# A change to a kernel

A Trainium2 kernel in raw Bass for eight cores. Each change is traced through the code before it is run; then its result is given, and at the end why.

## The inputs

From the reference program:

~~~python
kernel_name = 'mk_adaln_d1_jaxref_2048_9f650e'
def setup_inputs(seed: int = 0):
    np.random.seed(seed)
    _w = jnp.asarray
    def _L0_attn_setup():
        import jax, jax.numpy as jnp
        import numpy as np
        DIM = 2048
        SEGMENT_LEN = 128
        HEADS = 32
        DIM_HEAD = 64
        P = 16
        SCALE = 1.0 / np.sqrt(DIM_HEAD)
        key = jax.random.key(seed)
        ks = jax.random.split(key, 4)
        seq = jax.random.normal(ks[0], (2, 8192, DIM), dtype=jnp.float32)
        w_norm = jnp.ones((DIM,), dtype=jnp.float32)
        w_qkv = jax.random.normal(ks[1], (DIM, 3 * HEADS * DIM_HEAD), dtype=jnp.float32) * 0.02
        w_out = jax.random.normal(ks[2], (HEADS * DIM_HEAD, DIM), dtype=jnp.float32) * 0.02
        pm = jax.random.normal(ks[3], (2, HEADS, P, DIM_HEAD), dtype=jnp.float32) * 0.02
        return {'seq': seq, 'w_norm': w_norm, 'w_qkv': w_qkv, 'w_out': w_out, 'pm': pm}
    _L0_attn_in = _L0_attn_setup()
    def _L0_ffn_setup():
        import jax, jax.numpy as jnp
        import numpy as np
        DIM = 2048
        HID = 5632
        ZERO_POINT = 128.0
        def _qlinear(x, wq, scale):
            W = (wq.astype(jnp.float32) - ZERO_POINT) * scale[:, None]
            return jnp.einsum('bsd,hd->bsh', x, W)
        key = jax.random.key(seed)
        ks = jax.random.split(key, 7)
        B, S = (4, 2048)
        sg = jax.random.uniform(ks[1], (HID,)) * (0.02 / np.sqrt(DIM)) + 0.0001
        su = jax.random.uniform(ks[3], (HID,)) * (0.02 / np.sqrt(DIM)) + 0.0001
        sd = jax.random.uniform(ks[5], (DIM,)) * (0.02 / np.sqrt(HID)) + 0.0001
        return {'x': jax.random.normal(ks[0], (B, S, DIM), dtype=jnp.float32), 'wq_gate': jax.random.randint(ks[2], (HID, DIM), 0, 256, dtype=jnp.int32), 's_gate': sg, 'wq_up': jax.random.randint(ks[4], (HID, DIM), 0, 256, dtype=jnp.int32), 's_up': su, 'wq_down': jax.random.randint(ks[6], (DIM, HID), 0, 256, dtype=jnp.int32), 's_down': sd}
    _L0_ffn_in = _L0_ffn_setup()
    _L0_c = _w((lambda *s: np.random.randn(*s).astype(np.float32) * 0.05)(2, 2048))
    _L0_wmod = _w((lambda *s: np.random.randn(*s).astype(np.float32) * 0.05)(2048, 6 * 2048) * (2048 ** -0.5))
    _d = {
        "L0_attn_seq": _L0_attn_in["seq"],
        "L0_attn_w_norm": _L0_attn_in["w_norm"],
        "L0_attn_w_qkv": _L0_attn_in["w_qkv"],
        "L0_attn_w_out": _L0_attn_in["w_out"],
        "L0_attn_pm": _L0_attn_in["pm"],
        "L0_ffn_wq_gate": _L0_ffn_in["wq_gate"],
        "L0_ffn_s_gate": _L0_ffn_in["s_gate"],
        "L0_ffn_wq_up": _L0_ffn_in["wq_up"],
        "L0_ffn_s_up": _L0_ffn_in["s_up"],
        "L0_ffn_wq_down": _L0_ffn_in["wq_down"],
        "L0_ffn_s_down": _L0_ffn_in["s_down"],
        "L0_c": _L0_c,
        "L0_wmod": _L0_wmod,
    }
    _x0 = _d["L0_attn_seq"]
    _d["L0_attn_seq"] = jax.random.normal(jax.random.fold_in(jax.random.key(seed), 1), (2, 8192, 2048), dtype=_x0.dtype)
    del _x0
    return _d
~~~

## The kernel

This version passes the check below. Parts that the changes do not touch are left out, as marked.

~~~python
import numpy as np
import concourse.bass as bass
import concourse.mybir as mybir
from contextlib import ExitStack
from concourse.bass_utils import run_bass_kernel_spmd
F32 = mybir.dt.float32
BF16 = mybir.dt.bfloat16
F32R = mybir.dt.float32r
I32 = mybir.dt.int32
AF = mybir.ActivationFunctionType
ALU = mybir.AluOpType
AX = mybir.AxisListType
D = 2048
TCORE = 2048
# ... lines 15 to 18 left out
FC = 16
HC = 44
NG = 4
GT = 512
# ... lines 23 to 28 left out
INV_D = 1.0 / D
SPLIT = 64.0
XT = 0
CA, SA = 8192, 16384
RA0 = 8192
XH = 24576
H2 = 24576
RL = 57344
X1 = (0, 8192, 16384, 57344)
# ... lines 38 to 43 stand in the diff
GX = 157696
GUHI, GULO = G, G + 45056
W = 163840
IS = 176128
TMP = 192512
RB = 196608
XR = 200704
CONST = 204800
TOP = 212672
# ... lines 53 to 61 left out
    def hit(self, *point, by=1):
        self.n += by
        self.points[point] = self.n
    def at(self, *point):
        return 1 if self.known is None else self.known[point]
def load_index(kind, g, i):
    first = {"w": 0, "o": 48, "gate": 64, "up": 65, "d": 152}[kind]
    step = 2 if kind in ("gate", "up") else 1
    return g * 196 + first + step * i
def program(known):
# ... lines 72 to 78 left out
    d_wout = din("wout", [4, 128, FC, 512])
    d_wmod = din("wmod", [24, 128, FC, 512])
# ... lines 81 to 95 left out
    base = nc.sbuf_base - TOP
    PB = [st.enter_context(nc.psum_tensor("pb%d" % i, [128, 512], F32)).ap()
# ... lines 98 to 103 left out
    mm, dv, ac, pl = signal("mm"), signal("dv"), signal("ac"), signal("pl")
# ... lines 105 to 118 left out
    ost = [signal("ost%d" % i) for i in range(2)]
# ... lines 120 to 125 left out
    def vb(off, *shape):
        n = int(np.prod(shape))
        ap = A[:, off // 4: off // 4 + n // 2].bitcast(BF16)
        if len(shape) == 2:
            ap = ap.rearrange("p (a b) -> p a b", b=shape[1])
        return ap
    def f32r(name, off, *shape):
        n = int(np.prod(shape))
        ap = nc.alloc_sbuf_tensor_at(name, [128, n], F32R, offset=base + off).ap()
# ... lines 135 to 146 stand in the diff
    vt = [vf(VT + i * 2048, GT) for i in range(2)]
    vbt = [vf(VB + i * 4096, WIN, 128) for i in range(2)]
    sm = [vf(SM + i * 2560, WIN, KEYS) for i in range(2)]
    pt = [vf(PT + i * 4096, WIN, 128) for i in range(2)]
    x1t = [vf(o, D) for o in X1]
    ca1b, sab = vf(CA, D), vf(SA, D)
    xf = [vf(o, D) for o in (XT, 98304, 106496, 114688)]
    tmps = nc.alloc_sbuf_tensor_at("tmps", [128, 1024], F32, offset=base + TMP).ap()
    tmp = [tmps[:, i * 512:(i + 1) * 512] for i in range(2)]
    xn = vf(RA1 + 8192, D)
    xr = [vf(XR + i * 2048, 512) for i in range(2)]
    z3 = [vf(AO + 24576 + i * 2048, 512) for i in range(4)]
    stage_f = [vf(IS + i * 8192, D) for i in range(2)]
# ... lines 160 to 162 left out
    wmodt = [vf(RL + i * 4096, 2, 512) for i in range(4)]
    mrow = [A[0:1, (RB + i * 2048) // 4: (RB + i * 2048) // 4 + 512] for i in range(2)]
    ident = vf(CONST + C_ID, 128)
    identb = vb(CONST + C_IDB, 128)
    mask = vb(CONST + C_MASK, 4 * KEYS)
# ... lines 168 to 180 left out
    sume = vf(CONST + C_STAT + 640, WIN)
    zt = vf(CONST + C_ZT, 512)
    ztrow = A[0:1, (CONST + C_ZT) // 4: (CONST + C_ZT) // 4 + 512]
    sdrow = A[0:1, (CONST + C_SD) // 4: (CONST + C_SD) // 4 + 512]
    t_wn, t_sg, t_su, t_c = (A[0:n, (TMP + i * 512) // 4: (TMP + i * 512) // 4 + 128]
                             for i, n in enumerate((16, HC, HC, 16)))
# ... lines 187 to 205 stand in the diff
        return ap.rearrange("p (a b) -> p a b", b=128)
    def tok(i):
        return slice(i * 128, (i + 1) * 128)
    def strip(i):
        return slice(i * 512, (i + 1) * 512)
    def in512(ap):
        return ap.rearrange("p (a b) -> p a b", b=512)
    def sync_program(s):
        for o, i in ((ident, d_id[:, :]), (t_c, d_c[:, :]), (t_wn, d_wn[:, :]),
                     (t_sg, d_sg[:, :]), (t_su, d_su[:, :]), (identb, d_idb[:, :]),
                     (mask, d_mask[:, :]), (flat(pmk), d_pmk[:, :])):
# ... lines 217 to 225 left out
        for g in range(NG):
            for m in range(48):
                if m >= 2:
                    s.wait_ge(dv.h, dv.at("b", g, 2 * m - 3))
                elif g > 0:
                    s.wait_ge(ac.h, ac.at("cd", g - 1, 42 + m))
                s.dma_start(out=stage_f[m % 2], in_=d_wqkv[(m % 3) * 16 + m // 3]) \
                    .then_inc(ld[m % 2].h, 16)
# ... lines 234 to 240 stand in the diff
                    .then_inc(ld[j % 2].h, 16)
                ld[j % 2].hit("o", g, j, by=16)
            for h in range(HC):
# ... lines 244 to 256 stand in the diff
                if k >= 2:
                    s.wait_ge(ac.h, ac.at("cd", g, k - 2))
                elif k == 1:
                    s.wait_ge(ac.h, ac.at("cu", g, HC - 1))
                else:
                    s.wait_ge(dv.h, dv.at("cg", g, HC - 1))
# ... lines 263 to 266 left out
    def pool_program(p):
        for i in range(4):
            p.dma_start(out=xf[i], in_=d_x[tok(i), :]).then_inc(xt[i].h, 16)
# ... lines 270 to 278 left out
        for i in range(2):
            p.wait_ge(ost[i].h, ost[i].at(NG - 1, 3, 2 + i))
# ... lines 281 to 320 left out
        for hc in range(16):
# ... lines 322 to 341 left out
    def pool_x(p, g, i):
        if i < 3:
            p.wait_ge(mm.h, mm.at("qkv", g, 95))
        else:
            p.wait_ge(mm.h, mm.at("out", g, 0))
        p.dma_start(out=x1t[i], in_=d_x[tok(4 * g + i), :]).then_inc(xb[i].h, 16)
# ... lines 348 to 364 left out
    def pool_out(p, g):
# ... lines 366 to 376 left out
        for i in range(4 if g < NG - 1 else 0):
            p.wait_ge(dv.h, dv.at("x1", g, 3, i))
            p.dma_start(out=d_out[tok(4 * g + i), :], in_=x1t[i]).then_inc(x1s[i].h, 16)
            x1s[i].hit(g, by=16)
    def pool_ffn(p, g):
# ... lines 382 to 386 left out
        if g < NG - 1:
            p.wait_ge(dv.h, dv.at("xn", g, 0))
            p.dma_start(out=xf[0], in_=d_x[tok(4 * g + 4), :]).then_inc(xt[0].h, 16)
# ... lines 390 to 401 left out
        for fb in range(4):
            for i in range(4):
                p.wait_ge(dv.h, dv.at("z", g, fb, i))
                p.dma_start(out=d_out[tok(4 * g + i), strip(fb)], in_=zslot(fb, i), accum_op=ALU.add) \
                    .then_inc(ost[i % 2].h, 16)
                ost[i % 2].hit(g, fb, i, by=16)
# ... lines 408 to 411 left out
    def pool_last(p, g):
        pool_gb(p, g, 0)
        pool_gb(p, g, 1)
        for fb in range(4):
            for i in range(4):
                p.wait_ge(dv.h, dv.at("z", g, fb, i))
                p.dma_start(out=d_out[tok(4 * g + i), strip(fb)], in_=x1t[i][:, strip(fb)]) \
                    .then_inc(ost[i % 2].h, 16)
                ost[i % 2].hit(g, fb, i, by=16)
            if fb < 2:
                pool_gb(p, g, fb + 2)
    def pool_xt(p, g, i):
        p.wait_ge(mm.h, mm.at("t1", g + 1, i - 1, 3))
        p.dma_start(out=xf[0], in_=d_x[tok(4 * g + 4 + i), :]).then_inc(xt[0].h, 16)
        xt[0].hit(g + 1, i, by=16)
    def tensor_program(t):
# ... lines 428 to 435 left out
        for q in range(32):
# ... lines 437 to 440 left out
            for jj in range(4):
                fc = 4 * (q % 4) + jj
                m = t.matmul(PB[4 + n % 2], sct[:, fc:fc + 1].broadcast_to((128, 128)),
                             wfront[q % 8][:, jj, :], start=(fc == 0), stop=(fc == 15))
# ... lines 445 to 454 left out
    def tensor_t1(t, g, i):
        base = (0, 4, 0, 4)[i] if g == 0 else (4, 4, 0, 0)[i]
        t.wait_ge(ac.h, ac.at("r", g, i))
        for q in range(4):
# ... lines 459 to 467 left out
            for jj in range(4):
                fc = 4 * q + jj
                m = t.matmul(PB[base + q][:, jj * 128:(jj + 1) * 128],
                             xtile(g, i)[:, fc * 128:(fc + 1) * 128], ident,
                             is_transpose=True, start=(jj == 0), stop=(jj == 3))
            m.then_inc(mm.h, 1)
            mm.hit("t1", g, i, q)
    def tensor_qkv(t, g, m):
        bank = PB[m % 2]
# ... lines 477 to 483 left out
        for half in range(2):
            n = 2 * m + half
            t.wait_ge(dv.h, dv.at("b", g, n))
            for j in range(8):
                fc = 8 * half + j
                if m == 0:
                    t.wait_ge(dv.h, dv.at("ra", g, fc))
                t.matmul(bank, wc[n % 3][:, j, :], xh[:, fc, :], start=(fc == 0), stop=False)
                i = t.matmul(bank, wb[n % 3][:, j, :], ra[half][:, j, :], start=False, stop=(fc == 15))
            i.then_inc(mm.h, 1)
            mm.hit("qkv", g, n)
    def tensor_pt(t, g, hc):
        t.wait_ge(dv.h, dv.at("pn", g, hc))
        for half in range(2):
# ... lines 498 to 501 left out
            for w in range(4):
                m = t.matmul(PB[4 + half][0:KEYS, tok(w)], sm[hc % 2][:, 4 * half + w, :], ident,
                             is_transpose=True, start=(w == 0), stop=(w == 3))
            m.then_inc(mm.h, 1)
            mm.hit("pT", g, hc, half)
    def tensor_vt(t, g, hc, half):
        if half:
            t.wait_ge(ac.h, ac.at("vb", g, hc, 0))
# ... lines 510 to 516 stand in the diff
            c = (4 * half + w) * DH
            m = t.matmul(PB[6][0:DH, tok(w)], vt[hc % 2][:, c:c + DH], ident,
                         is_transpose=True, start=(w == 0), stop=(w == 3))
        m.then_inc(mm.h, 1)
        mm.hit("vt", g, hc, half)
    def tensor_av(t, g, hc):
        t.wait_ge(ac.h, ac.at("vb", g, hc, 1))
        t.wait_ge(ac.h, ac.at("pt", g, hc, 1))
        t.wait_ge(vpm[hc % 2].h, vpm[hc % 2].at(g, hc))
        for w in range(WIN):
            for r in range(2):
                c = slice(r * DH, r * DH + DH)
# ... lines 529 to 532 left out
    def tensor_s(t, g, hc):
# ... lines 534 to 536 left out
        for half in range(2):
# ... lines 538 to 541 left out
            bank = PB[2 + half]
            t.matmul(bank[:, 0:4 * KEYS], identb, mask, start=True, stop=False)
            for w4 in range(4):
                w = 4 * half + w4
                for r in range(2):
                    c = slice(r * DH, r * DH + DH)
                    m = t.matmul(bank[c, w4 * KEYS:(w4 + 1) * KEYS], qb[hc % 2][c, w * DH:(w + 1) * DH],
# ... lines 549 to 552 left out
    def tensor_moda(t, hc):
# ... lines 554 to 556 left out
        t.matmul(PB[7][0:1, :], ones, tmp[hc % 2], start=True, stop=True).then_inc(mm.h, 1)
        mm.hit("moda", hc)
    def tensor_attn(t, g):
        for hc in range(16):
# ... lines 561 to 565 left out
                tensor_vt(t, g, hc - 1, 1)
                tensor_pt(t, g, hc - 1)
                if g == 0:
                    tensor_moda(t, hc - 1)
            tensor_qkv(t, g, 3 * hc + 2)
# ... lines 571 to 610 stand in the diff
                    t.wait_ge(cbl.h, cbl.at("all"))
                    t.matmul(PB[7][:, 0:16], t_cb, ident[0:16, 0:16], is_transpose=True,
                             start=True, stop=False)
# ... lines 614 to 643 stand in the diff
            if i == 0:
                t.wait_ge(dv.h, dv.at("x1", g, 2, q))
            else:
                t.wait_ge(ac.h, ac.at("h2h", g, i - 1, q))
            for jj in range(4):
                fc = 4 * q + jj
                m = t.matmul(PB[q][:, jj * 128:(jj + 1) * 128], xn[:, fc * 128:(fc + 1) * 128], ident,
# ... lines 651 to 663 stand in the diff
                t.wait_ge(dv.h, dv.at("x1", g, 3, 0))
# ... lines 665 to 690 stand in the diff
            fb, cq = k // 11, k % 11
            base = 4 * (fb % 2)
            t.wait_ge(ac.h, ac.at("cd", g, k))
            if fb == 0:
                t.wait_ge(dv.h, dv.at("gulo", g, 4 * cq + 3))
            for hh in range(4):
                h = 4 * cq + hh
                for tt in range(4):
# ... lines 699 to 709 left out
                    t.matmul(PB[base + tt], guhi[:, h, tok(tt)], d_slot(k)[:, hh, :],
                             start=(h == 0), stop=False)
                    m = t.matmul(PB[base + tt], gulo[:, h, tok(tt)], d_slot(k)[:, hh, :],
# ... lines 713 to 754 left out
    def scalar_sq(a, g, i):
# ... lines 756 to 759 left out
        a.activation(out=rl[:, :, tok(i)], in_=in4(xtile(g, i)), func=AF.Square,
                     accum_out=ss1[:, i:i + 1])
        a.drain()
        a.activation(out=ss1[:, i:i + 1], in_=ss1[:, i:i + 1], func=AF.Sqrt, bias=epsrms,
                     scale=INV_D).then_inc(ac.h, 1)
        ac.hit("sq", g, i)
    def scalar_std(a, g, i):
        a.wait_ge(dv.h, dv.at("var1", g, i))
        a.drain()
        a.activation(out=rs1[:, i:i + 1], in_=mv1[i][:, 1:2], func=AF.Sqrt, bias=epsln,
                     scale=1.0).then_inc(ac.h, 1)
# ... lines 771 to 776 left out
    def scalar_r1(a, g, i, q0):
        base = (0, 4, 0, 4)[i] if g == 0 else (4, 4, 0, 0)[i]
        for q in (q0, q0 + 1):
# ... lines 780 to 785 left out
            a.wait_ge(mm.h, mm.at("t1", g, i, q))
            for jj in range(4):
                fc = 4 * q + jj
                a.drain()
                a.mul(tmp[q % 2][:, tok(jj)], PB[base + q][:, tok(jj)], wnc[:, fc:fc + 1])
            a.drain()
            a.activation(out=xh[:, 4 * q:4 * q + 4, tok(i)], in_=in4(tmp[q % 2]),
                         func=AF.Copy).then_inc(ac.h, 1)
            ac.hit("r1h", g, i, q)
    def scalar_c(a, g, n):
        m = n // 2
        if n >= 3:
            a.wait_ge(mm.h, mm.at("qkv", g, n - 3))
        elif g == 0:
            a.wait_ge(mm.h, mm.at("t1", 0, 0, 3))
        elif n == 0:
            a.wait_ge(mm.h, mm.at("t1", g, 3, 3))
        else:
            a.wait_ge(mm.h, mm.at("down", g - 1, 39 + 2 * n))
        a.wait_ge(ld[m % 2].h, ld[m % 2].at("w", g, m))
        a.drain()
# ... lines 807 to 829 stand in the diff
        a.wait_ge(mm.h, mm.at("qkv", g, 6 * hc + 5))
        a.drain()
# ... lines 832 to 840 stand in the diff
        a.drain()
        a.activation(out=flat(sm[hc % 2]), in_=flat(sm[hc % 2]), func=AF.Exp).then_inc(ac.h, 1)
        ac.hit("exp", g, hc)
    def scalar_vb(a, g, hc, half):
        a.wait_ge(mm.h, mm.at("vt", g, hc, half))
        a.drain()
        a.activation(out=vbt[hc % 2][0:DH, 4 * half:4 * half + 4, :], in_=in4(PB[6][0:DH, :]),
                     func=AF.Copy).then_inc(ac.h, 1)
        ac.hit("vb", g, hc, half)
    def scalar_pt(a, g, hc):
        for half in range(2):
            a.wait_ge(mm.h, mm.at("pT", g, hc, half))
            a.drain()
            a.activation(out=pt[hc % 2][0:KEYS, 4 * half:4 * half + 4, :],
                         in_=in4(PB[4 + half][0:KEYS, :]), func=AF.Copy).then_inc(ac.h, 1)
            ac.hit("pt", g, hc, half)
    def scalar_attn(a, g):
        for hc in range(16):
# ... lines 859 to 872 left out
            a.wait_ge(mm.h, mm.at("qkv", g, 6 * hc + 3))
            a.drain()
            a.activation(out=kb[hc % 2][:, :, 0:DH],
                         in_=PB[(3 * hc + 1) % 2].rearrange("p (a b) -> p a b", b=DH),
                         func=AF.Copy).then_inc(ac.h, 1)
            ac.hit("k", g, hc)
            if hc >= 1:
                scalar_vb(a, g, hc - 1, 1)
                scalar_pt(a, g, hc - 1)
            if hc < 15:
# ... lines 883 to 903 stand in the diff
            a.wait_ge(dv.h, dv.at("cbT"))
            a.wait_ge(mm.h, mm.at("moda", 15))
        scalar_std2(a, g, 0)
        for i in range(4):
            scalar_affine(a, g, i, 0)
            scalar_h2(a, g, i, 0)
            scalar_h2(a, g, i, 1)
            scalar_affine(a, g, i, 2)
            scalar_h2(a, g, i, 2)
            if i < 3:
                scalar_std2(a, g, i + 1)
            scalar_h2(a, g, i, 3)
    def scalar_std2(a, g, i):
        a.wait_ge(dv.h, dv.at("var2", g, i))
        a.drain()
        a.activation(out=rs2[:, i:i + 1], in_=mv2[i][:, 1:2], func=AF.Sqrt, bias=epsln,
                     scale=1.0).then_inc(ac.h, 1)
        ac.hit("std2", g, i)
    def scalar_affine(a, g, i, q):
        if q >= 2:
            a.wait_ge(dv.h, dv.at("h2", g, i, q - 2))
        elif i > 0:
            a.wait_ge(dv.h, dv.at("h2", g, i - 1, q + 2))
        a.wait_ge(mm.h, mm.at("t2", g, i, q))
        for jj in range(4):
            fc = 4 * q + jj
            a.drain()
            a.activation(out=tmp[q % 2][:, tok(jj)], in_=PB[q][:, tok(jj)], func=AF.Identity,
                         scale=cbc[:, fc:fc + 1], bias=sbc[:, fc:fc + 1])
    def scalar_h2(a, g, i, q):
# ... lines 934 to 947 stand in the diff
        a.drain()
        a.activation(out=flat(up_slot(h)), in_=stage_i[1], func=AF.Identity, bias=m128,
                     scale=1.0).then_inc(ac.h, 1)
        ac.hit("cu", g, h)
    def scalar_cd(a, g, k):
# ... lines 953 to 962 left out
        a.activation(out=flat(d_slot(k)), in_=stage_i[k % 2], func=AF.Identity, bias=m128,
                     scale=1.0).then_inc(ac.h, 1)
        ac.hit("cd", g, k)
    def scalar_gu(a, g):
        for h in range(HC):
            if h >= 2:
                a.wait_ge(dv.h, dv.at("guf", g, h - 2))
            elif g > 0:
                a.wait_ge(ost[h].h, ost[h].at(g - 1, 3, 2 + h))
            a.wait_ge(mm.h, mm.at("gate", g, h))
            a.drain()
            a.activation(out=xr[h % 2], in_=PB[4 + h % 2], func=AF.Silu,
                         scale=sgc[:, h:h + 1]).then_inc(ac.h, 1)
# ... lines 976 to 985 left out
            a.activation(out=guhi[:, h, :], in_=tmp[h % 2], func=AF.Copy).then_inc(ac.h, 1)
# ... lines 987 to 1059 left out
    def vector_stat(v, g, i):
# ... lines 1061 to 1067 left out
        v.bn_aggr(mv1[i], flat(bn1)).then_inc(dv.h, 1)
        dv.hit("var1", g, i)
    def vector_h(v, g, i):
# ... lines 1071 to 1074 left out
        v.scalar_tensor_tensor(x, x, mv1[i][:, 0:1], ca1b, ALU.subtract, ALU.mult)
# ... lines 1076 to 1081 left out
        v.scalar_tensor_tensor(x, x, rs1[:, i:i + 1], sab, ALU.mult, ALU.add).then_inc(dv.h, 1)
# ... lines 1083 to 1088 left out
    def vector_r1(v, g, i):
        for q in range(4):
            v.wait_ge(ac.h, ac.at("r1h", g, i, q))
            v.drain()
            v.tensor_tensor(rl[:, 4 * q:4 * q + 4, tok(i)], in4(tmp[q % 2]),
                            xh[:, 4 * q:4 * q + 4, tok(i)], ALU.subtract).then_inc(dv.h, 1)
            dv.hit("r1", g, i, q)
    def vector_ra(v, g, first, last):
        if first == 8 and g > 0:
            v.wait_ge(mm.h, mm.at("down", g - 1, 43))
        elif first == 0 and g == 0:
            v.wait_ge(msf.h, msf.at("all"))
        for fc in range(first, last):
            v.drain()
            v.scalar_tensor_tensor(ra[fc // 8][:, fc % 8, :], rl[:, fc, :], SPLIT, xh[:, fc, :],
                                   ALU.mult, ALU.add).then_inc(dv.h, 1)
            dv.hit("ra", g, fc)
    def vector_b(v, g, n):
        m = n // 2
        if n == 1 and g > 0:
            v.wait_ge(mm.h, mm.at("down", g - 1, 42))
        v.wait_ge(ac.h, ac.at("c", g, n))
        v.drain()
# ... lines 1112 to 1131 stand in the diff
        for half in range(2):
            s4 = PB[2 + half][:, 0:4 * KEYS].rearrange("p (a b) -> p a b", b=KEYS)
            c = slice(4 * half, 4 * half + 4)
            v.wait_ge(mm.h, mm.at("s", g, hc, half))
            v.drain()
            v.reduce_max(mx[:, c], s4, axis=AX.X)
            v.drain()
            v.tensor_tensor(sm[hc % 2][:, c, :], s4, mx[:, c].unsqueeze(2).broadcast_to((128, 4, KEYS)),
                            ALU.subtract).then_inc(dv.h, 1)
            dv.hit("sub", g, hc, half)
    def vector_pn(v, g, hc):
# ... lines 1143 to 1149 left out
        v.tensor_tensor(p, p, sume.unsqueeze(2).broadcast_to((128, WIN, KEYS)), ALU.mult).then_inc(dv.h, 1)
        dv.hit("pn", g, hc)
    def vector_acc(v, hc, qt):
        acc = tmp[hc % 2]
        if qt == 0 and hc >= 2:
            v.wait_ge(mm.h, mm.at("moda", hc - 2))
        for jj in range(4):
            fc = 4 * qt + jj
            q = 8 * hc + fc // 2
# ... lines 1159 to 1161 left out
            if fc == 0:
                m = v.tensor_scalar_mul(acc, wmodt[q % 4][:, 0, :], sct[:, fc:fc + 1])
            else:
                m = v.scalar_tensor_tensor(acc, wmodt[q % 4][:, jj % 2, :], sct[:, fc:fc + 1], acc,
                                           ALU.mult, ALU.add)
# ... lines 1167 to 1169 left out
    def vector_mrow(v, hc):
# ... lines 1171 to 1180 left out
        else:
            v.drain()
            v.tensor_scalar(ztrow, PB[7][0:1, :], 0.0, 2.0, ALU.is_ge, ALU.mult)
            v.drain()
            v.scalar_tensor_tensor(row, ztrow, -1.0, PB[7][0:1, :], ALU.add, ALU.mult)
# ... lines 1186 to 1188 left out
            m = v.scalar_tensor_tensor(row, ztrow, -1.0, row, ALU.add, ALU.mult)
            if which == 5:
                v.wait_ge(sdl.h, sdl.at(hc))
                v.drain()
                m = v.tensor_tensor(row, row, sdrow, ALU.mult)
            m.then_inc(dv.h, 1)
        dv.hit("mrow", hc)
    def vector_attn(v, g):
        for hc in range(16):
# ... lines 1198 to 1205 stand in the diff
            elif g > 0:
                vector_z(v, g - 1, 3, 0)
                vector_z(v, g - 1, 3, 1)
            vector_b(v, g, 6 * hc + 3)
            if hc >= 2:
                v.wait_ge(mm.h, mm.at("s", g, hc - 2))
            v.wait_ge(mm.h, mm.at("qkv", g, 6 * hc + 1))
# ... lines 1213 to 1225 left out
                vector_acc(v, hc, 1)
                if hc >= 1:
                    vector_mrow(v, hc - 1)
            if hc < 15:
                vector_b(v, g, 6 * hc + 7)
            if g == 0:
# ... lines 1232 to 1264 stand in the diff
        vector_x1(v, g, 3, 0)
        vector_var(v, g, 0)
        vector_xn(v, g, 0)
        vector_cg(v, g, 1)
        for tt in range(4):
            vector_affine(v, g, tt, 1)
            vector_h2(v, g, tt, 0)
            vector_h2(v, g, tt, 1)
            if tt < 3:
                vector_x1(v, g, 3, tt + 1)
                vector_var(v, g, tt + 1)
            vector_affine(v, g, tt, 3)
            vector_h2(v, g, tt, 2)
            if tt < 3:
                vector_xn(v, g, tt + 1)
            vector_h2(v, g, tt, 3)
    def vector_var(v, g, tt):
        v.drain()
        v.bn_aggr(mv2[tt], flat(bn2[tt])).then_inc(dv.h, 1)
        dv.hit("var2", g, tt)
    def vector_xn(v, g, tt):
        v.wait_ge(ac.h, ac.at("std2", g, tt))
        v.drain()
        v.reciprocal(rs2[:, tt:tt + 1], rs2[:, tt:tt + 1])
# ... lines 1289 to 1291 left out
        v.tensor_scalar(xn, x1t[tt], mv2[tt][:, 0:1], rs2[:, tt:tt + 1],
                        ALU.subtract, ALU.mult).then_inc(dv.h, 1)
        dv.hit("xn", g, tt)
    def vector_affine(v, g, i, q):
        v.wait_ge(mm.h, mm.at("t2", g, i, q))
        for jj in range(4):
            fc = 4 * q + jj
            v.drain()
            m = v.tensor_scalar(tmp[q % 2][:, tok(jj)], PB[q][:, tok(jj)], cbc[:, fc:fc + 1],
                                sbc[:, fc:fc + 1], ALU.mult, ALU.add)
        m.then_inc(dv.h, 1)
        dv.hit("aff", g, i, q)
# ... lines 1304 to 1311 stand in the diff
            v.wait_ge(rb[fb % 2].h, rb[fb % 2].at("ga", g, fb))
# ... lines 1313 to 1319 stand in the diff
        v.drain()
        v.tensor_tensor(zt, PB[4 * (fb % 2) + tt], rbt[fb % 2], ALU.mult)
        v.drain()
        v.tensor_tensor(x, zt, x, ALU.add).then_inc(dv.h, 1)
        dv.hit("x1", g, fb, tt)
        v.drain()
# ... lines 1326 to 1334 stand in the diff
        v.drain()
        v.tensor_scalar_add(flat(gate_slot(h)), stage_i[0], -128.0).then_inc(dv.h, 1)
        dv.hit("cg", g, h)
    def vector_gu(v, g):
        for h in range(HC):
# ... lines 1340 to 1344 left out
            v.scalar_tensor_tensor(tmp[h % 2], PB[6 + h % 2], suc[:, h:h + 1], xr[h % 2],
                                   ALU.mult, ALU.mult).then_inc(dv.h, 1)
            dv.hit("guf", g, h)
            if h < HC - 2:
                vector_cg(v, g, h + 2)
            v.wait_ge(ac.h, ac.at("guh", g, h))
            v.drain()
            v.tensor_tensor(gulo[:, h, :], tmp[h % 2], guhi[:, h, :], ALU.subtract).then_inc(dv.h, 1)
# ... lines 1353 to 1367 left out
        for tt in range(4):
# ... lines 1369 to 1376 left out
        for fb in (1, 2):
# ... lines 1378 to 1386 left out
    def vector_z(v, g, fb, tt):
# ... lines 1388 to 1390 left out
        if g == NG - 1:
            x = x1t[tt][:, strip(fb)]
            v.drain()
            v.tensor_tensor(zt, PB[4 * (fb % 2) + tt], rbt[fb % 2], ALU.mult)
            v.drain()
            v.tensor_tensor(x, zt, x, ALU.add).then_inc(dv.h, 1)
            dv.hit("z", g, fb, tt)
            return
        if 0 < fb < 3 and tt < 2:
            v.wait_ge(ost[tt].h, ost[tt].at(g, fb - 1, tt + 2))
        elif fb < 3 and tt >= 2:
            v.wait_ge(ost[tt - 2].h, ost[tt - 2].at(g, fb, tt - 2))
        v.drain()
        v.tensor_tensor(zslot(fb, tt), PB[4 * (fb % 2) + tt], rbt[fb % 2], ALU.mult).then_inc(dv.h, 1)
# ... lines 1405 to 1416 left out
def kernel(L0_attn_seq, L0_attn_w_norm, L0_attn_w_qkv, L0_attn_w_out, L0_attn_pm,
# ... lines 1418 to 1423 left out
    wqkv = np.ascontiguousarray(
        f32(L0_attn_w_qkv).reshape(FC, 128, 48, 128).transpose(2, 1, 0, 3)).reshape(48, 128, D)
    wout = np.ascontiguousarray(
        f32(L0_attn_w_out).reshape(FC, 128, 4, 512).transpose(2, 1, 0, 3))
    wmod = np.ascontiguousarray(
        f32(L0_wmod).reshape(FC, 128, 24, 512).transpose(2, 1, 0, 3))
    wg = np.ascontiguousarray(
        np.asarray(L0_ffn_wq_gate, dtype=np.int32).reshape(HC, 128, FC, 128)
        .transpose(0, 3, 2, 1)).reshape(HC, 128, D)
    wu = np.ascontiguousarray(
        np.asarray(L0_ffn_wq_up, dtype=np.int32).reshape(HC, 128, FC, 128)
# ... lines 1435 to 1456 left out
    for core in range(8):
        bi = core // 4
        t0 = (core % 4) * TCORE
        in_maps.append({
            "x": np.ascontiguousarray(x[bi, t0:t0 + TCORE, :]),
# ... lines 1462 to 1470 left out
    for core in range(8):
        bi = core // 4
        t0 = (core % 4) * TCORE
        out[bi, t0:t0 + TCORE, :] = res.results[core]["out"]
    return out
~~~

## The check

Each version is built for the chip and then run in the instruction-level simulator with its race detector on. The run must end, and the outputs must be finite and agree with the reference within bounds. A version can fail by a data race, a semaphore race, a deadlock, NaN or inf, wrong values, a read of memory that it has not written, or a refusal by the build. The simulator fills memory that was never written with NaN and refuses most reads of bytes that still belong to an earlier tile. The race detector takes semaphore waits and drains, with what follows from them, as order. Queue order serves between TensorE's matmuls and transposes, except in the row-tile case below; on another engine it does not order a compute instruction's write after an earlier compute instruction's read, whatever the distance. It also counts as data races, when nothing orders them, two engines on one PSUM bank and 32-partition quadrant, reads included; two matmuls from different row tiles of one tiling mode into one bank and quadrant; and two Pool instructions in which different Q7 cores both read or both write the same 16 partitions, the cores being counted from each operand's start partition. A wait on an engine's compute instruction covers its earlier compute instructions. Most reads of SBUF or PSUM bytes last written under another tensor's name are refused, padding included.

## Change 1, to the kernel above

~~~diff
--- before.py
+++ after.py
@@ -38,6 +38,7 @@
 UPODD = 65536
 G = 73728
 RA1 = 73728
+AOH = 24576
 AO = 90112
 ATT = 122880
 QB, KB, VT, VB, SM, PT = ATT, ATT + 4096, ATT + 9216, ATT + 13312, ATT + 21504, ATT + 26624
@@ -135,12 +136,19 @@
         return ap.rearrange("p (a b) -> p a b", b=shape[1])
     xh = f32r("xh", XH, FC, GT)
     ra = [f32r("ra0", RA0, 8, GT), f32r("ra1", RA1, 8, GT)]
-    wc = [f32r("wc%d" % i, o, 8, 128) for i, o in enumerate((XT, W + 8192, W + 4096))]
-    wb = [f32r("wb%d" % i, o, 8, 128) for i, o in enumerate((XT + 4096, W, GX))]
+    wc = [f32r("wc%d" % i, o, 8, 128) for i, o in enumerate((XT, W, W + 4096))]
+    wb = [f32r("wb%d" % i, o, 8, 128) for i, o in enumerate((XT + 4096, W + 8192, GX))]
     rl = nc.alloc_sbuf_tensor_at("rl", [128, FC * GT], BF16, offset=base + RL).ap() \
         .rearrange("p (a b) -> p a b", b=GT)
-    h2hi, h2lo = vb(H2, FC, GT), vb(H2 + 16384, FC, GT)
-    aohi, aolo = vb(AO, FC, GT), vb(AO + 16384, FC, GT)
+    h2 = vb(H2, 4 * 2 * FC, 128).rearrange("p (t k f) c -> p t k f c", k=2, f=FC)
+    aoh = nc.alloc_sbuf_tensor_at("aoh", [128, FC * GT], F32R, offset=base + AOH).ap() \
+        .rearrange("p (t f c) -> p t f c", f=FC, c=128)
+    ao = nc.alloc_sbuf_tensor_at("ao", [128, FC * GT], F32, offset=base + AO).ap() \
+        .rearrange("p (a b) -> p a b", b=GT)
+    aor = f32r("aor", AO, FC, GT)
+    oslots = (65536, 73728, 81920, 163840, 122880, 131072, 139264, 147456, 155648)
+    oc = {o: f32r("oc%d" % o, o, 2, 512) for o in (57344,) + oslots}
+    ob = {o: f32r("ob%d" % o, o + 4096, 2, 512) for o in (57344,) + oslots}
     guhi, gulo = vb(GUHI, HC, GT), vb(GULO, HC, GT)
     qb = [vf(QB + i * 2048, GT) for i in range(2)]
     kb = [vf(KB + i * 2560, WIN, KEYS) for i in range(2)]
@@ -187,19 +195,17 @@
     t_cb, t_sb = (A[0:16, (XR + i * 512) // 4: (XR + i * 512) // 4 + 128] for i in range(2))
     def xtile(g, i):
         return xf[i] if g == 0 else xf[0]
-    def o_slot(j):
-        at0, at1, at2, at3 = (ATT + i * 8192 for i in range(4))
-        o = (RL, RL + 8192, RA1, RA1 + 8192, W, at0, at1, at2, at3,
-             RA1, RA1 + 8192, W, at0, at1, at2, RA1)[j]
-        return vb(o, 4, 512), vb(o + 4096, 4, 512)
+    def o_slot(n):
+        o = 57344 if n == 0 else 122880 if n == 30 else oslots[(n - 1) % 9]
+        return oc[o], ob[o]
     def zslot(fb, i):
         return xr[i % 2] if fb < 3 else z3[i]
     def gate_slot(h):
-        return vb((W, W + 8192)[h % 2], FC, 128)
+        return vb((W + 8192, W)[h % 2], FC, 128)
     def up_slot(h):
         return vb((W + 4096, UPODD)[h % 2], FC, 128)
     def d_slot(k):
-        return vb(W + (k % 3) * 4096, 4, 512)
+        return vb(W + (2 - k % 3) * 4096, 4, 512)
     def flat(ap):
         return ap.rearrange("p a b -> p (a b)")
     def in4(ap):
@@ -234,7 +240,7 @@
                 ld[m % 2].hit("w", g, m, by=16)
             for j in range(16):
                 if j >= 2:
-                    s.wait_ge(dv.h, dv.at("olo", g, j - 2))
+                    s.wait_ge(dv.h, dv.at("ob", g, 2 * j - 3))
                 else:
                     s.wait_ge(dv.h, dv.at("b", g, 93 + 2 * j))
                 s.dma_start(out=in512(stage_f[j % 2]), in_=d_wout[j // 4, :, 4 * (j % 4):4 * (j % 4) + 4, :]) \
@@ -244,13 +250,13 @@
                 if h >= 1:
                     s.wait_ge(dv.h, dv.at("cg", g, h - 1))
                 else:
-                    s.wait_ge(dv.h, dv.at("olo", g, 14))
+                    s.wait_ge(dv.h, dv.at("ob", g, 29))
                 s.dma_start(out=stage_i[0], in_=d_wg[h]).then_inc(ld[0].h, 16)
                 ld[0].hit("gate", g, h, by=16)
                 if h >= 1:
                     s.wait_ge(ac.h, ac.at("cu", g, h - 1))
                 else:
-                    s.wait_ge(dv.h, dv.at("olo", g, 15))
+                    s.wait_ge(dv.h, dv.at("ob", g, 31))
                 s.dma_start(out=stage_i[1], in_=d_wu[h]).then_inc(ld[1].h, 16)
                 ld[1].hit("up", g, h, by=16)
             for k in range(44):
@@ -510,7 +516,7 @@
         else:
             t.wait_ge(ac.h, ac.at("v", g, hc))
             if hc > 0:
-                t.wait_ge(dv.h, dv.at("ao", g, hc - 1))
+                t.wait_ge(ac.h, ac.at("ao", g, hc - 1))
             elif g > 0:
                 t.wait_ge(dv.h, dv.at("z", g - 1, 3, 2))
         for w in range(4):
@@ -571,40 +577,37 @@
             if hc > 0:
                 tensor_av(t, g, hc - 1)
             tensor_s(t, g, hc)
-    def tensor_o(t, g, j, tt, c, first, last):
-        hi, lo = o_slot(j)
-        bank = PB[4 * (j // 4 % 2) + tt]
-        cc = 4 * (j % 4) + c
-        t.matmul(bank, aohi[:, cc, tok(tt)], hi[:, c, :], start=first, stop=False)
-        t.matmul(bank, aohi[:, cc, tok(tt)], lo[:, c, :], start=False, stop=False)
-        return t.matmul(bank, aolo[:, cc, tok(tt)], hi[:, c, :], start=False, stop=last)
+    def tensor_o(t, g, n, tt, c, first, last):
+        wc_, wb_ = o_slot(n)
+        bank = PB[4 * (n // 8 % 2) + tt]
+        cc = 2 * (n % 8) + c
+        t.matmul(bank, aoh[:, tt, cc, :], wc_[:, c, :], start=first, stop=False)
+        return t.matmul(bank, aor[:, cc, tok(tt)], wb_[:, c, :], start=False, stop=last)
     def tensor_out(t, g):
-        for j in range(4):
-            t.wait_ge(dv.h, dv.at("olo", g, j))
-            if j == 0:
+        for n in range(8):
+            t.wait_ge(dv.h, dv.at("ob", g, n))
+            t.wait_ge(dv.h, dv.at("or", g, 2 * n + 1))
+            if n == 0:
                 for tt in range(4):
                     if tt == 0:
                         t.wait_ge(ac.h, ac.at("v", g, 15))
                     elif tt >= 2:
                         t.wait_ge(dv.h, dv.at("sub", g, 15, tt - 2))
-                    for c in range(4):
-                        m = tensor_o(t, g, j, tt, c, c == 0, False)
+                    for c in range(2):
+                        m = tensor_o(t, g, n, tt, c, c == 0, False)
             else:
-                for c in range(4):
-                    if j == 3 and c == 3:
-                        t.wait_ge(dv.h, dv.at("ao", g, 15))
-                    elif j == 3 and c == 2:
-                        t.wait_ge(dv.h, dv.at("ao", g, 14))
+                for c in range(2):
                     for tt in range(4):
-                        m = tensor_o(t, g, j, tt, c, False, j == 3 and c == 3)
+                        m = tensor_o(t, g, n, tt, c, False, n == 7 and c == 1)
             m.then_inc(mm.h, 1)
-            mm.hit("out", g, j)
-            if j == 0:
+            mm.hit("out", g, n)
+            if n == 1:
                 tensor_vt(t, g, 15, 0)
                 if g == 0:
                     tensor_moda(t, 15)
-            elif j == 1:
+            elif n == 2:
                 tensor_vt(t, g, 15, 1)
+            elif n == 3:
                 tensor_pt(t, g, 15)
                 if g == 0:
                     t.wait_ge(dv.h, dv.at("mrow", 15))
@@ -614,30 +617,36 @@
                     t.matmul(PB[7][:, 16:32], t_sb, ident[0:16, 0:16], is_transpose=True,
                              start=False, stop=True).then_inc(mm.h, 1)
                     mm.hit("cbT")
-            elif j == 2:
+            elif n == 4:
                 tensor_av(t, g, 15)
-        for j in range(4, 12):
-            t.wait_ge(dv.h, dv.at("olo", g, j))
-            for c in range(4):
+        for n in range(8, 24):
+            t.wait_ge(dv.h, dv.at("ob", g, n))
+            for c in range(2):
                 for tt in range(4):
-                    if c == 0 and j == 4 and g == 0 and tt == 3:
+                    if c == 0 and n == 8 and g == 0 and tt == 3:
                         t.wait_ge(dv.h, dv.at("cbT"))
-                    if c == 0 and j == 8:
+                    if c == 0 and n == 16:
                         t.wait_ge(dv.h, dv.at("x1", g, 0, tt))
-                    m = tensor_o(t, g, j, tt, c, j % 4 == 0 and c == 0, j % 4 == 3 and c == 3)
+                    m = tensor_o(t, g, n, tt, c, n % 8 == 0 and c == 0, n % 8 == 7 and c == 1)
             m.then_inc(mm.h, 1)
-            mm.hit("out", g, j)
+            mm.hit("out", g, n)
         for tt in range(4):
             t.wait_ge(dv.h, dv.at("x1", g, 1, tt))
-            for j in range(12, 16):
+            order = (24, 25, 26, 27, 28, 29, 31, 30) if tt < 3 else (31, 28, 24, 25, 26, 27, 29, 30)
+            for i, n in enumerate(order):
                 if tt == 0:
-                    t.wait_ge(dv.h, dv.at("olo", g, j))
-                for c in range(4):
-                    m = tensor_o(t, g, j, tt, c, j == 12 and c == 0, j == 15 and c == 3)
-                if j == 13 and tt > 0:
-                    tensor_t2(t, g, tt - 1)
+                    t.wait_ge(dv.h, dv.at("ob", g, n))
+                for c in range(2):
+                    m = tensor_o(t, g, n, tt, c, i == 0 and c == 0, i == 7 and c == 1)
+                if tt == 3 and i < 2:
+                    m.then_inc(mm.h, 1)
+                    mm.hit("of", g, i)
+                if tt == 3 and i == 3:
+                    tensor_t2(t, g, 2)
             m.then_inc(mm.h, 1)
             mm.hit("o3", g, tt)
+            if 1 <= tt < 3:
+                tensor_t2(t, g, tt - 1)
     def tensor_t2(t, g, i):
         t.wait_ge(dv.h, dv.at("xn", g, i))
         for q in range(4):
@@ -651,13 +660,14 @@
                              is_transpose=True, start=(jj == 0), stop=(jj == 3))
             m.then_inc(mm.h, 1)
             mm.hit("t2", g, i, q)
-    def tensor_ffn1(t, bank, w, cols):
+    def tensor_ffn1(t, bank, w, t0, t1):
+        out = in4(PB[bank][:, t0 * 128:t1 * 128])
         for fc in range(FC):
-            t.matmul(PB[bank][:, cols], w[:, fc, :], h2hi[:, fc, cols], start=(fc == 0), stop=False)
-            m = t.matmul(PB[bank][:, cols], w[:, fc, :], h2lo[:, fc, cols], start=False, stop=(fc == 15))
+            t.matmul(out, w[:, fc, :], h2[:, t0:t1, 0, fc, :], start=(fc == 0), stop=False)
+            m = t.matmul(out, w[:, fc, :], h2[:, t0:t1, 1, fc, :], start=False, stop=(fc == 15))
         return m
     def tensor_gu(t, g):
-        early, late = slice(0, 256), slice(256, 512)
+        early, late = (0, 2), (2, 4)
         for h in range(2):
             t.wait_ge(dv.h, dv.at("cg", g, h))
             if h == 0:
@@ -665,26 +675,26 @@
                 t.wait_ge(dv.h, dv.at("h2", g, 1, 3))
             else:
                 t.wait_ge(dv.h, dv.at("x1", g, 3, 1))
-            tensor_ffn1(t, 4 + h, gate_slot(h), early)
+            tensor_ffn1(t, 4 + h, gate_slot(h), *early)
             t.wait_ge(ac.h, ac.at("cu", g, h))
             t.wait_ge(dv.h, dv.at("x1", g, 3, 2 + h))
-            tensor_ffn1(t, 6 + h, up_slot(h), early)
+            tensor_ffn1(t, 6 + h, up_slot(h), *early)
             if h == 0:
                 tensor_t2(t, g, 3)
         t.wait_ge(dv.h, dv.at("h2", g, 3, 3))
         for h in range(2):
-            tensor_ffn1(t, 4 + h, gate_slot(h), late).then_inc(mm.h, 1)
+            tensor_ffn1(t, 4 + h, gate_slot(h), *late).then_inc(mm.h, 1)
             mm.hit("gate", g, h)
-            tensor_ffn1(t, 6 + h, up_slot(h), late).then_inc(mm.h, 1)
+            tensor_ffn1(t, 6 + h, up_slot(h), *late).then_inc(mm.h, 1)
             mm.hit("up", g, h)
         for h in range(2, HC):
             t.wait_ge(dv.h, dv.at("cg", g, h))
             t.wait_ge(ac.h, ac.at("silu", g, h - 2))
-            tensor_ffn1(t, 4 + h % 2, gate_slot(h), slice(0, GT)).then_inc(mm.h, 1)
+            tensor_ffn1(t, 4 + h % 2, gate_slot(h), 0, 4).then_inc(mm.h, 1)
             mm.hit("gate", g, h)
             t.wait_ge(ac.h, ac.at("cu", g, h))
             t.wait_ge(dv.h, dv.at("guf", g, h - 2))
-            tensor_ffn1(t, 6 + h % 2, up_slot(h), slice(0, GT)).then_inc(mm.h, 1)
+            tensor_ffn1(t, 6 + h % 2, up_slot(h), 0, 4).then_inc(mm.h, 1)
             mm.hit("up", g, h)
     def tensor_down(t, g):
         for k in range(44):
@@ -807,23 +817,31 @@
         a.activation(out=flat(wc[n % 3]), in_=stage_f[m % 2][:, (n % 2) * 1024:(n % 2 + 1) * 1024],
                      func=AF.Copy, scale=1.0 - 1.0 / SPLIT).then_inc(ac.h, 1)
         ac.hit("c", g, n)
-    def scalar_ohi(a, g, j):
-        hi, lo = o_slot(j)
-        if j <= 1:
+    def scalar_oc(a, g, n):
+        j = n // 2
+        if n <= 1:
             if g == 0:
                 a.wait_ge(dv.h, dv.at("acc", 127))
-        elif j <= 3:
+        elif n <= 4:
             a.wait_ge(mm.h, mm.at("qkv", g, 95))
-        elif j == 4:
-            a.wait_ge(mm.h, mm.at("qkv", g, 95))
-        elif j <= 8:
+        elif n == 5:
+            a.wait_ge(mm.h, mm.at("s", g, 15))
+        elif n <= 9:
             a.wait_ge(mm.h, mm.at("av", g, 15))
         else:
-            a.wait_ge(mm.h, mm.at("out", g, (2, 3, 4, 5, 6, 7, 9)[j - 9]))
+            a.wait_ge(mm.h, mm.at("out", g, 23 if n == 30 else n - 9))
         a.wait_ge(ld[j % 2].h, ld[j % 2].at("o", g, j))
         a.drain()
-        a.activation(out=flat(hi), in_=stage_f[j % 2], func=AF.Copy).then_inc(ac.h, 1)
-        ac.hit("ohi", g, j)
+        a.activation(out=flat(o_slot(n)[0]), in_=stage_f[j % 2][:, (n % 2) * 1024:(n % 2 + 1) * 1024],
+                     func=AF.Copy, scale=1.0 - 1.0 / SPLIT).then_inc(ac.h, 1)
+        ac.hit("oc", g, n)
+    def scalar_aoh(a, g, hc):
+        if hc == 0:
+            a.wait_ge(mm.h, mm.at("qkv", g, 95))
+        a.drain()
+        a.activation(out=aoh[:, :, hc, :], in_=in4(ao[:, hc, :]), func=AF.Copy,
+                     scale=1.0 / SPLIT).then_inc(ac.h, 1)
+        ac.hit("aoh", g, hc)
     def scalar_v(a, g, hc):
         if hc >= 2:
             a.wait_ge(mm.h, mm.at("vt", g, hc - 2, 1))
@@ -832,9 +850,12 @@
         a.activation(out=vt[hc % 2], in_=PB[(3 * hc + 2) % 2], func=AF.Copy).then_inc(ac.h, 1)
         ac.hit("v", g, hc)
     def scalar_ao(a, g, hc):
+        if hc == 12 and g > 0:
+            a.wait_ge(ost[0].h, ost[0].at(g - 1, 3, 2))
+            a.wait_ge(ost[1].h, ost[1].at(g - 1, 3, 3))
         a.wait_ge(mm.h, mm.at("av", g, hc))
         a.drain()
-        a.activation(out=aohi[:, hc, :], in_=PB[6], func=AF.Copy).then_inc(ac.h, 1)
+        a.activation(out=ao[:, hc, :], in_=PB[6], func=AF.Copy, scale=SPLIT).then_inc(ac.h, 1)
         ac.hit("ao", g, hc)
     def scalar_exp(a, g, hc):
         a.wait_ge(dv.h, dv.at("sub", g, hc, 1))
@@ -883,21 +904,31 @@
                 scalar_c(a, g, 6 * hc + 6)
                 scalar_c(a, g, 6 * hc + 7)
             else:
-                scalar_ohi(a, g, 0)
-                scalar_ohi(a, g, 1)
+                scalar_oc(a, g, 0)
+                scalar_oc(a, g, 1)
     def scalar_out(a, g):
         scalar_v(a, g, 15)
+        for hc in range(4):
+            scalar_aoh(a, g, hc)
         scalar_ao(a, g, 14)
         scalar_exp(a, g, 15)
-        scalar_ohi(a, g, 2)
+        scalar_oc(a, g, 2)
+        scalar_aoh(a, g, 4)
+        scalar_aoh(a, g, 5)
+        scalar_oc(a, g, 3)
         scalar_vb(a, g, 15, 0)
-        scalar_ohi(a, g, 3)
+        scalar_aoh(a, g, 6)
+        scalar_aoh(a, g, 7)
+        scalar_oc(a, g, 4)
         scalar_vb(a, g, 15, 1)
+        for hc in range(8, 15):
+            scalar_aoh(a, g, hc)
+        scalar_oc(a, g, 5)
         scalar_pt(a, g, 15)
-        scalar_ohi(a, g, 4)
         scalar_ao(a, g, 15)
-        for j in range(5, 16):
-            scalar_ohi(a, g, j)
+        scalar_aoh(a, g, 15)
+        for n in range(6, 32):
+            scalar_oc(a, g, n)
         scalar_cu(a, g, 0)
         scalar_cu(a, g, 1)
         if g == 0:
@@ -934,14 +965,12 @@
         if q % 2:
             a.wait_ge(dv.h, dv.at("aff", g, i, q))
         a.drain()
-        a.activation(out=h2hi[:, 4 * q:4 * q + 4, tok(i)], in_=in4(tmp[q % 2]),
+        a.activation(out=h2[:, i, 0, 4 * q:4 * q + 4, :], in_=in4(tmp[q % 2]),
                      func=AF.Copy).then_inc(ac.h, 1)
         ac.hit("h2h", g, i, q)
     def scalar_cu(a, g, h):
-        if h == 0:
-            a.wait_ge(mm.h, mm.at("out", g, 11))
-        elif h == 1:
-            a.wait_ge(mm.h, mm.at("out", g, 3))
+        if h <= 1:
+            a.wait_ge(mm.h, mm.at("of", g, h))
         else:
             a.wait_ge(mm.h, mm.at("up", g, h - 2))
         a.wait_ge(ld[1].h, ld[1].at("up", g, h))
@@ -1112,20 +1141,19 @@
         v.tensor_tensor(flat(wb[n % 3]), stage_f[m % 2][:, (n % 2) * 1024:(n % 2 + 1) * 1024],
                         flat(wc[n % 3]), ALU.subtract).then_inc(dv.h, 1)
         dv.hit("b", g, n)
-    def vector_olo(v, g, j):
-        hi, lo = o_slot(j)
-        v.wait_ge(ac.h, ac.at("ohi", g, j))
-        v.drain()
-        v.tensor_tensor(flat(lo), stage_f[j % 2], flat(hi), ALU.subtract).then_inc(dv.h, 1)
-        dv.hit("olo", g, j)
-    def vector_ao(v, g, hc):
-        v.wait_ge(ac.h, ac.at("ao", g, hc))
-        if hc == 8 and g > 0:
-            v.wait_ge(ost[0].h, ost[0].at(g - 1, 3, 2))
-            v.wait_ge(ost[1].h, ost[1].at(g - 1, 3, 3))
-        v.drain()
-        v.tensor_tensor(aolo[:, hc, :], PB[6], aohi[:, hc, :], ALU.subtract).then_inc(dv.h, 1)
-        dv.hit("ao", g, hc)
+    def vector_ob(v, g, n):
+        c, b = o_slot(n)
+        v.wait_ge(ac.h, ac.at("oc", g, n))
+        v.drain()
+        v.tensor_tensor(flat(b), stage_f[n // 2 % 2][:, (n % 2) * 1024:(n % 2 + 1) * 1024], flat(c),
+                        ALU.subtract).then_inc(dv.h, 1)
+        dv.hit("ob", g, n)
+    def vector_or(v, g, hc):
+        v.wait_ge(ac.h, ac.at("aoh", g, hc))
+        v.drain()
+        v.scalar_tensor_tensor(in4(aor[:, hc, :]), aoh[:, :, hc, :], 1.0 - SPLIT, in4(ao[:, hc, :]),
+                               ALU.mult, ALU.add).then_inc(dv.h, 1)
+        dv.hit("or", g, hc)
     def vector_sub(v, g, hc):
         if hc >= 2:
             v.wait_ge(mm.h, mm.at("pT", g, hc - 2, 1))
@@ -1198,8 +1226,6 @@
             vector_b(v, g, 6 * hc + 2)
             if hc == 0:
                 vector_ra(v, g, 12, 16)
-            if hc >= 2:
-                vector_ao(v, g, hc - 2)
             if hc >= 1:
                 vector_sub(v, g, hc - 1)
                 vector_pn(v, g, hc - 1)
@@ -1232,33 +1258,42 @@
                 vector_acc(v, hc, 2)
                 vector_acc(v, hc, 3)
             if hc == 15:
-                vector_olo(v, g, 0)
-                vector_olo(v, g, 1)
+                vector_ob(v, g, 0)
+                vector_ob(v, g, 1)
     def vector_out(v, g):
-        vector_ao(v, g, 14)
+        vector_or(v, g, 0)
+        vector_or(v, g, 1)
         vector_sub(v, g, 15)
+        vector_or(v, g, 2)
+        vector_or(v, g, 3)
         vector_pn(v, g, 15)
-        vector_olo(v, g, 2)
-        vector_olo(v, g, 3)
+        for n in range(2, 5):
+            vector_ob(v, g, n)
+            vector_or(v, g, 2 * n)
+            vector_or(v, g, 2 * n + 1)
         if g == 0:
             vector_mrow(v, 15)
+        for hc in range(10, 15):
+            vector_or(v, g, hc)
+        vector_ob(v, g, 5)
+        if g == 0:
             v.wait_ge(mm.h, mm.at("cbT"))
             v.drain()
             v.tensor_copy(cbc, PB[7][:, 0:16])
             v.drain()
             v.tensor_copy(sbc, PB[7][:, 16:32]).then_inc(dv.h, 1)
             dv.hit("cbT")
-        vector_olo(v, g, 4)
-        vector_ao(v, g, 15)
-        vector_olo(v, g, 5)
+        vector_or(v, g, 15)
+        for n in range(6, 11):
+            vector_ob(v, g, n)
         for tt in range(4):
             vector_x1(v, g, 0, tt)
-        for j in range(6, 10):
-            vector_olo(v, g, j)
+        for n in range(11, 19):
+            vector_ob(v, g, n)
         for tt in range(4):
             vector_x1(v, g, 1, tt)
-        for j in range(10, 16):
-            vector_olo(v, g, j)
+        for n in range(19, 32):
+            vector_ob(v, g, n)
         for tt in range(4):
             vector_x1(v, g, 2, tt)
         vector_cg(v, g, 0)
@@ -1304,8 +1339,8 @@
     def vector_h2(v, g, i, q):
         v.wait_ge(ac.h, ac.at("h2h", g, i, q))
         v.drain()
-        v.tensor_tensor(h2lo[:, 4 * q:4 * q + 4, tok(i)], in4(tmp[q % 2]),
-                        h2hi[:, 4 * q:4 * q + 4, tok(i)], ALU.subtract).then_inc(dv.h, 1)
+        v.tensor_tensor(h2[:, i, 1, 4 * q:4 * q + 4, :], in4(tmp[q % 2]),
+                        h2[:, i, 0, 4 * q:4 * q + 4, :], ALU.subtract).then_inc(dv.h, 1)
         dv.hit("h2", g, i, q)
     def vector_x1(v, g, fb, tt):
         if tt == 0:
@@ -1313,7 +1348,7 @@
         if fb == 0:
             v.wait_ge(xb[tt].h, xb[tt].at(g))
         if fb < 3:
-            v.wait_ge(mm.h, mm.at("out", g, 4 * fb + 3))
+            v.wait_ge(mm.h, mm.at("out", g, 8 * fb + 7))
         else:
             v.wait_ge(mm.h, mm.at("o3", g, tt))
         x = x1t[tt][:, strip(fb)]
@@ -1326,9 +1361,9 @@
         v.bn_stats(bn2[tt][:, fb, :], x)
     def vector_cg(v, g, h):
         if h == 0:
-            v.wait_ge(mm.h, mm.at("out", g, 11))
+            v.wait_ge(mm.h, mm.at("qkv", g, 95))
         elif h == 1:
-            v.wait_ge(mm.h, mm.at("out", g, 3))
+            v.wait_ge(mm.h, mm.at("of", g, 0))
         else:
             v.wait_ge(mm.h, mm.at("gate", g, h - 2))
         v.wait_ge(ld[0].h, ld[0].at("gate", g, h))
~~~

### Trace

1. Hunks in order.
 - Constants: adds AOH = 24576, the bytes of `xh` and H2.
 - Views: swaps `wc[1]` with `wb[1]` (W, W+8192). Merges h2 into one [t,k,f,c] view. Adds `aoh`, `ao`, `aor` and ten `oc`/`ob` pairs of 4096 bytes each.
 - Slots: new `o_slot(n)`; `gate_slot` parity and `d_slot` order flipped.
 - Sync: "olo" waits become "ob".
 - `tensor_vt`: the wait moves to `ac` "ao".
 - `tensor_o`/`tensor_out`: 32 half-chunks, two matmuls each; new "of" points; `tensor_t2` calls moved.
 - `tensor_ffn1`/`tensor_gu`: new h2 indexing.
 - Scalar: `scalar_oc`, `scalar_aoh`, `scalar_ao` scaled by 64, reordered `scalar_out`, `scalar_cu` on "of".
 - Vector: `vector_ob`, `vector_or`, reordered `vector_out`, `vector_cg(0)` on qkv 95, `vector_cg(1)` on "of" 0.

2. W region. `wc[1]`=W, `wc[2]`=W+4096, `wb[1]`=W+8192. For g>0, `d_slot` puts k=41 at W, k=42 at W+8192, k=43 at W+4096. `scalar_c` n=1 waits down 39+2=41 and n=2 waits 43; `vector_b` n=1 waits `mm.at("down", g - 1, 42)`. All three match. `d_slot(0)`=W+8192 follows even gates, k=1 follows even ups at W+4096, k=2 follows odd gates at W, the old pairing of roles.

3. `o_slot`. n=0: 57344; n=1: 65536; n=2: 73728; n=3: 81920; n=4: 163840; n=5..9: 122880 to 155648; n=10: 65536 again. Reuse waits `n - 9`: n=10 on out 1, n=31 (index 30%9=3, so 163840) on out 22, whose slot that was. n=30 goes to 122880, last used by n=23, and waits out 23. Each matches. First uses: n=2..4 lie on ra1 and wc1/wc2, free at qkv 95. n=5 covers 122880..131072, which is qb and most of kb, free after `mm.at("s", g, 15)`. n=6..9 cover the kb tail, vt, vb, sm, pt and GX, free after av 15.

4. x1t[3] is loaded at 57344 after `mm.at("out", g, 0)`. Does a later n use 57344? Only n=0 does, so no. `xn` at 81920..90112 meets slot 81920, last used by n=21, which precedes o3. That closes.

5. `aoh` occupies 24576..57344 over xh, and `scalar_aoh` hc=0 waits qkv 95. h2 tile i and aoh tile i are both 8192 bytes at 24576+8192i. h2 tile i is written after t2(i), which follows xn(i), x1(3,i) and o3(i), the last reader of aoh tile i. Closed.

6. `ao` and `aor` share bytes. `scalar_ao` writes under ao; `scalar_aoh` and `vector_or` read under ao; `vector_or` rewrites in place under aor with the same contiguous layout, after `ac.at("aoh", g, hc)`. Matmul reads aor after `dv.at("or", g, 2 * n + 1)`. The names agree. z3 starts at ao row 12 (114688), and `hc == 12` waits both ost semaphores.

7. Values. aoh holds round(ao64/64), and the weights are c=round(63w/64), b=w−c. aor = 64·ao − 63·aoh. With aoh≈ao the sum is ao·(63/64)w + ao·w/64, so it is consistent with the qkv scheme. Operands are F32R pairs, with fp32 PSUM output in one bank.

8. Early `scalar_out` order. Out 0 needs ob 0 and or 1; `vector_or` 0 and 1 precede `vector_sub` 15. vt(15,0) follows out 1, vt(15,1) follows out 2, pT follows out 3 and av follows out 4. Scalar vb(15,0) stands after oc 3, and what out 1 needs (aoh 3, oc 1) precedes it. vb(15,1) needs out 2, that is oc 2 and aoh 5, also earlier. Out 4 needs aoh 9, which follows vb(15,1) but needs only out 2. Out 7 needs or 15 through `scalar_aoh(15)`, after av 15. No cycle here.

9. The tail of `tensor_out`, g=0. At tt=0 the queue issues eight n and "o3" 0. At tt=1 it issues "o3" 1, then `if 1 <= tt < 3: tensor_t2(t, g, tt - 1)`, so t2(0). At tt=2 it issues "o3" 2, then t2(1). Only at tt=3 does it issue n=31 with `mm.hit("of", g, 0)` and n=28 with "of" 1, then t2(2) after the fourth n. So "of" 0 comes after t2(0) and t2(1) in TensorE's program order.

10. Who needs "of" 0? `scalar_cu(a, g, 0)`: `a.wait_ge(mm.h, mm.at("of", g, h))`. It sits in `scalar_out` after the oc loop and before `scalar_std2(a, g, 0)`. t2(0) opens with `t.wait_ge(dv.h, dv.at("xn", g, i))`. `vector_xn(0)` opens with `v.wait_ge(ac.h, ac.at("std2", g, tt))`. Is there an earlier "std2" 0? The only printed calls are in `scalar_out`, tile 0 after both `scalar_cu` calls. Chain: ScalarE cu(0) waits "of" 0; TensorE reaches "of" 0 only past t2(0); t2(0) waits xn(0); xn(0) waits std2(0); std2(0) is queued behind cu(0). This is a closed cycle.

11. Could the mm count reach "of" 0 another way? mm is one counter incremented by matmuls, and the value recorded for "of" 0 exceeds all counts through t2(0) and t2(1). With TensorE stopped before t2(0), the count stays at "o3" 1. The Trainium skill's PSUM page states that the ScalarE queue is strict FIFO, so std2(0) cannot pass the waiting cu(0).

12. A second cycle: `vector_cg(v, g, 1)` follows `vector_xn(v, g, 0)` and waits `mm.at("of", g, 0)`. t2(1) precedes "of" 0 and waits xn(1), which VectorE issues only after cg(1). So even with cu(0) out of the way TensorE and VectorE would stop each other. The old waits were out 11 and out 3, both ahead of every t2; the new ones name a point behind two of them.

13. Remaining places. cg(0) on W+8192 touches no o slot, so qkv 95 suffices. cu(0) on W+4096 and cg(1) on W follow n=31, and cu(1) on 65536 follows n=28; the bytes are right and only the queue position is wrong. The h2 views in `tensor_ffn1` split to [128, t1−t0, 128] and match `in4`.

14. Weighing: steps 2 to 8 show no earlier race, stale read or illegal operand in the printed lines. The cycle of step 10 involves no timing and is met in group 0 on every schedule, before any output block of the FFN exists. Unseen lines could add waits but cannot remove this one. The forecast is a deadlock among ScalarE, TensorE and VectorE at the end of the first group's out projection.

Verdict before the run: it deadlocks (chance of passing: 2 in 100).

### Result

The version deadlocked.

~~~text
DeadlockException: Deadlock detected!
simulate(): machine quiescent with 5 timeline(s) still parked — deadlock:
  Core 0: DVE waits for ACT, ACT waits for PE, PE waits for DVE.
  Core 0: DVE is stuck at I-36854 (EventSemaphore, just before kernel.py:1323): ac (Sem102) is 301 and must be >= 304. ACT I-44202 (Activation, kernel.py:978) would add 1, but comes 3 instructions after I-44199, where ACT is stuck; 1683 more instructions would add to it.
  Core 0: ACT is stuck at I-44199 (EventSemaphore, just before kernel.py:978): mm (Sem100) is 300 and must be >= 310. PE I-6078 (Matmult, kernel.py:659) would add 1, but comes 5 instructions after I-6073, where PE is stuck; 1357 more instructions would add to it.
  Core 0: PE is stuck at I-6073 (EventSemaphore, just before kernel.py:659): dv (Sem101) is 421 and must be >= 422. DVE I-36858 (TensorScalarPtr, kernel.py:1327) would add 1, but comes 4 instructions after I-36854, where DVE is stuck; 1524 more instructions would add to it.
  Core 0: SP is stuck at I-276 (EventSemaphore, just before kernel.py:260): ac (Sem102) is 301 and must be >= 302. ACT I-44202 (Activation, kernel.py:978) would add 1, but comes 3 instructions after I-44199, where ACT is stuck; 1683 more instructions would add to it.
  Core 0: PL is stuck at I-2094 (EventSemaphore, just before kernel.py:385): dv (Sem101) is 421 and must be >= 427. DVE I-36858 (TensorScalarPtr, kernel.py:1327) would add 1, but comes 4 instructions after I-36854, where DVE is stuck; 1524 more instructions would add to it.
~~~

## Trying a fix

Step 10 found this cycle. ScalarE holds at `scalar_cu` 0 for "of" 0, mm 310 against 300. TensorE holds in t2(0) for "xn" 0, dv 422. VectorE holds for "std2" 0, ac 304. The same cure serves step 12's cycle through `vector_cg` 1: both "of" points before t2(0).

~~~diff
--- before.py
+++ after.py
@@ -642,10 +642,8 @@
                     m.then_inc(mm.h, 1)
                     mm.hit("of", g, i)
-                if tt == 3 and i == 3:
-                    tensor_t2(t, g, 2)
+                if tt == 3 and i in (1, 3, 5):
+                    tensor_t2(t, g, i // 2)
             m.then_inc(mm.h, 1)
             mm.hit("o3", g, tt)
-            if 1 <= tt < 3:
-                tensor_t2(t, g, tt - 1)
     def tensor_t2(t, g, i):
         t.wait_ge(dv.h, dv.at("xn", g, i))
~~~

"of" 0 and 1 now precede every t2, so `scalar_cu` 0 and 1, "std2" 0, "xn" 0 and `vector_cg` 1 can proceed. "o3" 0 to 2 also precede the transposes, which use banks 0 to 3 while tile 3 accumulates in bank 7. Slot reuse and tile overlays keep their order. The remaining risk is a fault that the deadlock hid, in the later part of the group, or a left-out wait on an old "out" index. Chance of passing: 82 in 100.

The patched version passed the check.

The run confirms that the deadlock is gone in every group and that the interleaved transposes pass; it was not run on a chip. The patch cures the fault: the waits of `scalar_cu` 0 and 1 and of `vector_cg` 1 keep their targets, now ahead of every t2. It gives up the placement of t2(0) and t2(1) before tile 3, so VectorE and ScalarE get tiles 0 and 1 later in TensorE's order. The forecast's doubt about left-out waits met no fault in the check.

## Why change 1 failed

Each engine runs its program in order, so a wait holds everything behind it, here ScalarE's std2(0). That order comes from the code; ScalarE's strict FIFO is stated by the Trainium skill's PSUM page. In the earlier passing kernel `scalar_cu` and `vector_cg` waited on "out" 11 and 3, points ahead of every t2. A chip running the failing waits would hang too.

The trace in hindsight. Steps 9 to 11 decided it: PE, DVE and ACT stop at exactly the waits named there.

Step 12's second cycle shares its cause with the first, and its failing alone is not run. The patched version lacks both, since "of" 0 now precedes t2(0) and t2(1), while `vector_cg(v, g, 1)` keeps its place.

The pass, which keeps the rest of change 1, settles for the check the doubts on slots, names and values in steps 2 to 8 and the slot reuse of step 13. Step 7 leaned on the qkv scheme, printed only in part.

To carry over. When a wait is re-aimed at a later point of another engine's program, as from "out" 11 to "of" 0, list what that engine must first wait for, and what those points wait for in turn on every engine, and check that none of it is issued behind the new wait on the waiting engine. Here "xn" 0 is issued by VectorE, and only the next link, "std2" 0, stands behind the wait on ScalarE.
